# A change to a kernel

A Trainium2 kernel in raw Bass. Each change is traced through the code before it is run; then its result is given, and at the end why.

## The inputs

From the reference program:

~~~python
kernel_name = 'mk_flamingo_gated_d4_seqx_r8_bd17b5'
~~~

The reference program's inputs, by name, type and shape:

~~~text
x: float32 [32, 128, 128]
ctx_1024: float32 [32, 77, 128]
mask_BxSxS2_if1: int32 [32, 128, 77]
g_xattn: float32 [4]
g_ffn: float32 [4]
L0_xattn_W: float32 [128, 256]
L0_xattn_b: float32 [128]
L0_ffn_w_gate: float32 [384, 128]
L0_ffn_w_up: float32 [384, 128]
L0_ffn_w_down: float32 [128, 384]
L1_xattn_in_proj_weight: float32 [384, 128]
L1_xattn_in_proj_bias: float32 [384]
L1_xattn_out_w: float32 [128, 128]
L1_xattn_out_b: float32 [128]
L1_ffn_Wp: float32 [128, 128]
L1_ffn_sim_matrix: float32 [8, 128]
L1_ffn_temperature: float32 []
L1_ffn_W1: float32 [8, 128, 512]
L1_ffn_b1: float32 [8, 512]
L1_ffn_W2: float32 [8, 512, 128]
L1_ffn_b2: float32 [8, 128]
L2_xattn_Wq: float32 [128, 128]
L2_xattn_Wkv: float32 [128, 256]
L2_xattn_Wproj: float32 [128, 128]
L2_xattn_q_gamma: float32 [8]
L2_xattn_k_gamma: float32 [8]
L2_ffn_W1: float32 [128, 512]
L2_ffn_b1: float32 [512]
L2_ffn_quantum_phases: float32 [512]
L2_ffn_quantum_weights_real: float32 [512]
L2_ffn_quantum_weights_imag: float32 [512]
L2_ffn_W2: float32 [512, 128]
L2_ffn_b2: float32 [128]
L3_xattn_Wq: float32 [128, 128]
L3_xattn_Wk: float32 [128, 128]
L3_xattn_Wv: float32 [128, 128]
L3_xattn_Wo: float32 [128, 128]
L3_xattn_bo: float32 [128]
L3_ffn_gate_w: float32 [16, 128]
L3_ffn_Wg: float32 [16, 512, 128]
L3_ffn_Wu: float32 [16, 512, 128]
L3_ffn_Wd: float32 [16, 128, 512]
L3_ffn_Sg: float32 [256, 128]
L3_ffn_Su: float32 [256, 128]
L3_ffn_Sd: float32 [128, 256]
~~~

## The kernel

This version passes the check below. Parts that the changes do not touch are left out, as marked.

~~~python
from contextlib import ExitStack
import concourse.bass as bass
from concourse import mybir
F32 = mybir.dt.float32
BF16 = mybir.dt.bfloat16
I32 = mybir.dt.int32
I16 = mybir.dt.int16
ALU = mybir.AluOpType
ACT = mybir.ActivationFunctionType
X = mybir.AxisListType.X
RMAX = bass.bass_isa.ReduceOp.max
P = 128
D = 128
NT = 32
KEYS = 77
HEADS = 16
HD = D // HEADS
GROUPS = 4
HG = HEADS // GROUPS
NTOK = NT * P
BLK = 512
# ... lines 22 to 33 left out
class Sems:
    def __init__(self, nc, ctx, stage):
        self.nc, self.stage, self.made = nc, stage, []
        ctx.callback(self.clear)
    def one(self, name):
        self.made.append(self.nc.alloc_semaphore(f"{self.stage}_{name}"))
        return self.made[-1]
# ... lines 41 to 45 left out
class Chain:
    def __init__(self, eng, sem):
        self.eng, self.sem, self.n = eng, sem, 0
    def __call__(self, ins):
        ins.then_inc(self.sem, 1)
        self.n += 1
# ... lines 52 to 61 stand in the diff
        self.turned, self.kept = s.one("turned"), s.one("kept")
        self.rows, self.ranked = rows, s.one("ranked")
# ... lines 64 to 71 stand in the diff
        self.rstd = ctx.enter_context(nc.sbuf_tensor(stage + "_rstd", [P, NT], F32))
        self.shift = ctx.enter_context(nc.sbuf_tensor(stage + "_shift", [P, NT], F32))
    def chunk_of(self, b):
        return next(c for c, at in enumerate(self.at) if at.stop >= (b + 1) * TB)
    def stats(self, v, c):
        if self.ready:
            return
# ... lines 79 to 88 stand in the diff
        if not self.ready:
            sc.wait_ge(self.var_ready, at.stop)
        sc.activation(self.rstd[:, at], self.mv[:, at, 1], ACT.Sqrt, bias=self.t["eps_ln"][:]).then_inc(self.rooted, 1)
    def scales(self, v, c):
# ... lines 93 to 96 left out
        if self.rows is not None:
            v.tensor_tensor(self.rstd[:, at], self.rstd[:, at], self.rows[:, at], ALU.mult).then_inc(self.ranked, 1)
            v.wait_ge(self.ranked, c + 1)
        v.scalar_tensor_tensor(self.shift[:, at], self.mv[:, at, 0], -1.0, self.rstd[:, at], ALU.mult, ALU.mult).then_inc(self.scaled, 1)
    def centre(self, eng, e, b):
        eng.wait_ge(self.scaled, self.chunk_of(b) + 1)
        if self.ring and b >= 2:
            eng.wait_ge(self.turned, b - 1)
        for i in range(TB):
            if self.who[i] == e:
                n = b * TB + i
                xb, rstd, shift = self.t["x"][:, n * P:(n + 1) * P], self.rstd[:, n:n + 1], self.shift[:, n:n + 1]
                if e == "act":
                    ins = eng.activation(self.dst(n), xb, ACT.Identity, scale=rstd, bias=shift)
                else:
                    ins = eng.tensor_scalar(self.dst(n), xb, rstd, shift, ALU.mult, ALU.add)
        ins.then_inc(self.normed[e], 1)
    def turn(self, pe, b):
        for sem in self.normed.values():
            pe.wait_ge(sem, b + 1)
        if b >= self.banks:
            pe.wait_ge(self.kept, b - self.banks + 1)
        for i in range(TB):
            ins = pe.transpose(self.t["ps"][:, self.bank + b % self.banks, i * P:(i + 1) * P], self.dst(b * TB + i), self.t["ident"][:])
        ins.then_inc(self.turned, 1)
    def keep(self, sc, b):
        sc.wait_ge(self.turned, b + 1)
        sc.activation(self.t["xnT"][:, b * BLK:(b + 1) * BLK], self.t["ps"][:, self.bank + b % self.banks, :], ACT.Copy).then_inc(self.kept, 1)
def two_blocks(a):
    return lambda n: a[n // TB % 2][:, n % TB * P:(n % TB + 1) * P]
def concat_linear(nc, t, d):
    WB = 32
    NW = 9 * P // WB
    with ExitStack() as ctx:
        s = Sems(nc, ctx, "l0x")
        norm = Norm(nc, ctx, t, "l0x", s, two_blocks(t["stage"]), ("pool", "pool", "pool", "act"))
# ... lines 133 to 139 left out
        wscale, winv = (ctx.enter_context(nc.sbuf_tensor(f"l0x_{n}", [P, NW], F32)) for n in ("wscale", "winv"))
        ps, w = t["ps"], t["wstat"]
        ctx_sum = ctx.enter_context(nc.sbuf_tensor("l0x_ctx_sum", [P, NT], F32))
        mix = ctx.enter_context(nc.sbuf_tensor("l0x_mix", [P, P], F32))
        block = ctx.enter_context(nc.Block())
        NCH = len(Norm.CHUNKS)
# ... lines 146 to 162 left out
        def _(v):
# ... lines 164 to 174 left out
            def stats(c):
                for b in range(norm.at[c].start // TB, norm.at[c].stop // TB):
                    v.wait_ge(x_here[b], 16)
                norm.stats(v, c)
            stats(0)
            stats(1)
# ... lines 181 to 183 left out
            stats(2)
            norm.scales(v, 2)
            for c in range(3, NCH):
                stats(c)
# ... lines 188 to 210 left out
        def _(pool):
# ... lines 212 to 222 left out
            step(pool.affine_select(out=t["headmask"][:], in_=t["headmask"][:], compare_op=ALU.is_ge, fill=0.0,
                                    base=0, pattern=[[-HD, HEADS]], channel_multiplier=1))
            step(pool.affine_select(out=t["headmask"][:], in_=t["headmask"][:], compare_op=ALU.is_ge, fill=0.0,
                                    base=HD - 1, pattern=[[HD, HEADS]], channel_multiplier=-1))
            norm.centre(pool, "pool", 2)
            step(pool.tensor_scalar(t["blockones"][:].rearrange("p (h d) -> p h d", d=HD),
                                    t["headmask"][:].unsqueeze(2).broadcast_to([P, HEADS, HD]),
# ... lines 230 to 238 left out
            spread = t["to_features"][:].rearrange("p b (h d) -> p b h d", d=HD)
# ... lines 240 to 248 left out
        def _(pe):
# ... lines 250 to 254 left out
            def linears(b):
# ... lines 256 to 260 left out
                for i in range(TB):
                    n = b * TB + i
                    dst = ps[:, 2 + b % 4, i * P:(i + 1) * P]
                    pe.matmul(dst, t["xnT"][:, n * P:(n + 1) * P], w[:, 0:128], start=True, stop=False)
                    ins = pe.matmul(dst, t["ident"][:, n:n + 1].broadcast_to([P, P]), mix[:], start=False, stop=True)
# ... lines 266 to 293 left out
def norm_project(nc, t, d, layer, bias_qk=False, row_any=None):
    CH = 8
    NCH = NT // CH
    with ExitStack() as ctx:
        s = Sems(nc, ctx, layer + "np")
        stat, var_ready, rooted, recip, ranked, scaled, normed = (
            s.one("stat"), s.one("var_ready"), s.one("rooted"), s.one("recip"), s.one("ranked"),
            s.one("scaled"), s.one("normed"))
        turned, kept, q_made, q_kept = s.one("turned"), s.one("kept"), s.one("q_made"), s.one("q_kept")
        ps, w = t["ps"], t["wstat"]
        st = ctx.enter_context(nc.sbuf_tensor(layer + "_np_st", [P, NT, 6], F32))
        mv = ctx.enter_context(nc.sbuf_tensor(layer + "_np_mv", [P, NT, 2], F32))
        rstd = ctx.enter_context(nc.sbuf_tensor(layer + "_np_rstd", [P, NT], F32))
        shift = ctx.enter_context(nc.sbuf_tensor(layer + "_np_shift", [P, NT], F32))
        xn = [ctx.enter_context(nc.sbuf_tensor(f"{layer}_np_xn{p}", [P, BLK], F32)) for p in range(2)]
        block = ctx.enter_context(nc.Block())
        @block.vector
        def _(v):
            def stats(c):
                for n in range(c * CH, (c + 1) * CH):
                    v.bn_stats(st[:, n, :], t["x"][:, n * P:(n + 1) * P]).then_inc(stat, 1)
                for n in range(c * CH, (c + 1) * CH):
                    v.wait_ge(stat, n + 1)
                    v.bn_aggr(mv[:, n, :], st[:, n, :]).then_inc(var_ready, 1)
            def scales(c):
# ... lines 319 to 325 left out
                v.scalar_tensor_tensor(shift[:, at], mv[:, at, 0], -1.0, rstd[:, at], ALU.mult, ALU.mult).then_inc(scaled, 1)
            stats(0)
            for c in range(NCH):
                if c + 1 < NCH:
                    stats(c + 1)
# ... lines 331 to 362 left out
        def _(sc):
            bias = lambda i: dict(bias=t["cols"][:, i:i + 1]) if bias_qk else {}
            fn = ACT.Identity if bias_qk else ACT.Copy
            def root(c):
                at = slice(c * CH, (c + 1) * CH)
                sc.wait_ge(var_ready, (c + 1) * CH)
                sc.activation(rstd[:, at], mv[:, at, 1], ACT.Sqrt, bias=t["eps_ln"][:]).then_inc(rooted, 1)
# ... lines 370 to 383 left out
def load_keys(sp, t, kT, j, came):
    n = KV_TILES
    for h in range(HEADS):
        rows = slice(HD * h, HD * h + HD)
        sp.dma_start(t["kblk"][j % 2][rows, :, h % HG, :], kT[rows, j * n * KEYS:(j + 1) * n * KEYS].rearrange("p (n k) -> p n k", k=KEYS)).then_inc(came, 16)
def load_values(sp, t, vall, j, came):
    n = KV_TILES
    for c, row, key, many in V_RUNS:
# ... lines 392 to 398 stand in the diff
    MV = KV_TILES
    F1 = KEYS // 2
    F2 = F1 // 2
    TURN = (0, 1, 6)
    with ExitStack() as ctx:
        s = Sems(nc, ctx, layer)
        loads, k_here, v_here = s.one("loads"), s.two("k_here"), s.two("v_here")
        scored, first_maxed, maxed, first_shifted, shifted, exped, summed, recip = (
            s.one("scored"), s.one("first_maxed"), s.one("maxed"), s.one("first_shifted"), s.one("shifted"),
            s.one("exped"), s.one("summed"), s.one("recip"))
        folded_once, last_kept, folded = s.one("folded_once"), s.one("last_kept"), s.one("folded")
        widened, share_turned, both_kept, row_made, row_ready, out_kept = (
            s.one("widened"), s.one("share_turned"), s.one("both_kept"), s.one("row_made"), s.one("row_ready"), s.one("out_kept"))
        turned, turned_kept, heads_made, heads_kept, out_made, residual = (
# ... lines 413 to 419 stand in the diff
            return [ctx.enter_context(nc.sbuf_tensor(f"{layer}_{name}{p}", shape, F32)) for p in range(n)]
        kblk, vpad = t["kblk"], t["vpad"]
        prob = sbs("prob", [P, HEADS, KEYS], 4)
        pt, oT, both = sbs("pt", [L, PIECES, GROUPS, P], 2), sbs("oT", [P, P], 2), sbs("both", [P, 2 * P], 2)
        rden, rowmax, rowsum = sbs("rden", [P, HEADS], 2), sbs("rowmax", [P, HEADS], 2), sbs("rowsum", [P, HEADS], 2)
        half, gated, wide = sbs("half", [P, HEADS, F1 + 1], 2), sbs("gated", [P, D], 2), sbs("wide", [P, HEADS, HD], 2)
        bias_rows = sbs("bias_rows", [P, D], 1)[0] if bias_out else None
# ... lines 427 to 429 left out
        FIRST, LAST = slice(0, GROUPS - 1), slice(GROUPS - 1, GROUPS)
        def piece(g, c):
            return slice(GK * g + L * c, GK * g + min(L * c + L, GK))
        def by_group(a):
            return a[:].rearrange("p (b h) -> p b h", h=HG)
        @block.sync
        def _(sp):
            if bias_out:
                sp.dma_start(bias_rows[:], d[f"{layer}_bo"].partition_broadcast(P)).then_inc(loads, 16)
# ... lines 439 to 443 left out
            if router is not None:
                sp.dma_start(t["route_vec"][:], d[f"{router}_vec"]).then_inc(router_here, 16)
                sp.dma_start(w[:, 0:256], d[f"{router}_proj"]).then_inc(router_here, 16)
                sp.dma_start(t["route_temp"][:, 0:1], d[f"{router}_temp"].partition_broadcast(P)).then_inc(router_here, 16)
                sp.wait_ge(router_here, 48)
        @block.gpsimd
        def _(pool):
            def fold_once(n):
                pool.wait_ge(exped, n + 1)
                if n >= 2:
                    pool.wait_ge(summed, n - 1)
                pool.tensor_tensor(half[n % 2][:, :, 1:F1 + 1], prob[n % 4][:, :, 0:F1], prob[n % 4][:, :, F1:2 * F1], ALU.add).then_inc(folded_once, 1)
                pool.tensor_copy(half[n % 2][:, :, 0:1], prob[n % 4][:, :, KEYS - 1:KEYS]).then_inc(last_kept, 1)
            def fold_again(n):
# ... lines 458 to 469 left out
            def add(n):
                pool.wait_ge(out_kept, n + 1)
                if bias_out:
# ... lines 473 to 475 left out
            for k in range(NT + 2):
# ... lines 477 to 481 left out
                if bias_out and k < NT:
# ... lines 483 to 486 left out
        def _(pe):
            def score(n):
                j = n // MV
                if n % MV == 0 and j >= 2:
                    pe.wait_ge(k_here[j % 2], 16 * HEADS * (j // 2))
                if masked:
                    for part, done in ((FIRST, first_shifted), (LAST, shifted)):
                        if n >= 1:
                            pe.wait_ge(done, n)
                        for g in range(GROUPS)[part]:
                            pe.matmul(ps[:, 2 + g, 0:GK].rearrange("p (h k) -> p h k", k=KEYS), t["identb"][:],
                                      t["maskall"][:, n * KEYS:(n + 1) * KEYS].unsqueeze(1).broadcast_to([P, HG, KEYS]), start=True, stop=False)
                elif n >= 1:
                    pe.wait_ge(shifted, n)
                for g in range(GROUPS):
                    rows = slice(32 * g, 32 * g + 32)
                    ins = pe.matmul(ps[:, 2 + g, 0:GK], t["xnT"][rows, n * P:(n + 1) * P],
                                    kblk[j % 2][rows, n % MV, :, :].rearrange("p h k -> p (h k)"), start=not masked, stop=True,
                                    tile_position=(32 * g, 0))
                ins.then_inc(scored, 1)
            def turn(n):
                pe.wait_ge(exped, n + 1)
                weights = prob[n % 4][:].rearrange("p h k -> p (h k)")
                for c in range(PIECES):
                    if n >= 1:
                        pe.wait_ge(turned_kept, PIECES * (n - 1) + c + 1)
                    for g in range(GROUPS):
# ... lines 514 to 519 left out
            def weigh(n):
# ... lines 521 to 527 left out
                if n == 0 and bias_v:
                    pe.wait_ge(row_ready, 1)
                own = vpad[j % 2][:, :, n % MV, :].rearrange("k c (f g) -> k c g f", g=GROUPS)
                for c in range(PIECES):
                    pe.wait_ge(turned_kept, PIECES * n + c + 1)
                    rows = min(L, GK - L * c)
                    for g in range(GROUPS):
                        ins = pe.matmul(ps[32 * g:32 * g + 32, 7, 0:P], own[0:rows, c, g, :], pt[n % 2][0:rows, c, g, :],
# ... lines 536 to 542 left out
            if bias_v:
# ... lines 544 to 546 left out
            for k in range(NT + 2):
# ... lines 548 to 552 left out
                    turn_share(k - 1)
                if k < NT:
                    turn(k)
                if k + AHEAD < NT:
                    score(k + AHEAD)
        @block.scalar
        def _(sc):
            def exponent(n):
                sc.wait_ge(shifted, n + 1)
                sc.activation(prob[n % 4][:], prob[n % 4][:], ACT.Exp, scale=scale).then_inc(exped, 1)
            def keep_turned(n):
                if n >= 2:
                    sc.wait_ge(heads_made, n - 1)
                for c in range(PIECES):
                    rows = min(L, GK - L * c)
                    sc.wait_ge(turned, PIECES * n + c + 1)
                    sc.activation(pt[n % 2][0:rows, c, :, :].rearrange("k g q -> k (g q)"), ps[0:rows, TURN[c], :], ACT.Copy).then_inc(turned_kept, 1)
            def widen(n):
# ... lines 571 to 573 left out
                sc.activation(wide[n % 2][:], rden[n % 2][:].unsqueeze(2).broadcast_to([P, HEADS, HD]), ACT.Copy).then_inc(widened, 1)
            def keep_heads(n):
                sc.wait_ge(heads_made, n + 1)
                sc.wait_ge(share_turned, n + 1)
                if n >= 2:
                    sc.wait_ge(heads_kept, n - 1)
                sc.activation(both[n % 2][:], OT_SHARE, ACT.Copy).then_inc(both_kept, 1)
            def keep_out(n):
                sc.wait_ge(out_made, n + 1)
                if n >= 2:
                    sc.wait_ge(residual, n - 1)
                sc.activation(gated[n % 2][:], OUT, ACT.Copy, scale=t["gate"][:, gate_at:gate_at + 1]).then_inc(out_kept, 1)
            exponent(0)
# ... lines 587 to 595 stand in the diff
                    exponent(k + 1)
                if k + 1 == NT:
                    sc.activation(t["root_first"][:], t["eps_ln"][:], ACT.Sqrt).then_inc(root_warm, 1)
        @block.vector
        def _(v):
            def largest(n, part, done):
                v.wait_ge(scored, n + 1)
                v.tensor_reduce(by_group(rowmax[n % 2])[:, part, :], scores[:, part, :, :], X, ALU.max).then_inc(done, 1)
            def shift(n, part, known, done):
                v.wait_ge(known, n + 1)
                many = part.stop - part.start
                v.tensor_tensor(prob[n % 4][:].rearrange("p (b h) k -> p b h k", h=HG)[:, part, :, :], scores[:, part, :, :],
                                by_group(rowmax[n % 2])[:, part, :].unsqueeze(3).broadcast_to([P, many, HG, KEYS]), ALU.subtract).then_inc(done, 1)
            def raw_weights(n):
# ... lines 610 to 615 left out
                shift(n, FIRST, first_maxed, first_shifted)
# ... lines 617 to 621 left out
            def invert(n):
                if n >= 2:
                    v.wait_ge(widened, n - 1)
                v.wait_ge(summed, n + 1)
# ... lines 626 to 637 stand in the diff
                if bias_v:
                    v.wait_ge(row_made, 1)
                    v.tensor_tensor(bias_rows[:], bias_rows[:], ROW, ALU.add).then_inc(row_ready, 1)
                    v.wait_ge(row_ready, 1)
                v.tensor_scalar(bias_rows[:], bias_rows[:], t["gate"][:, gate_at:gate_at + 1], None, ALU.mult).then_inc(bias_scaled, 1)
            for k in range(NT + 3):
                if k + 1 < NT:
                    raw_weights(k + 1)
                if k >= 3:
# ... lines 647 to 653 stand in the diff
def quantised_ffn(nc, t, d, gate_at, later):
    KB = 352
    NK = NT * KEYS // KB
    C = 3
# ... lines 658 to 661 left out
    with ExitStack() as ctx:
        s = Sems(nc, ctx, "l0f")
        norm = Norm(nc, ctx, t, "l0f", s, two_blocks(t["stage"]), ("pool", "pool", "pool", "act"))
# ... lines 665 to 670 left out
        after = Norm(nc, ctx, t, "l0f_after", Sems(nc, ctx, "l0f_after"), two_blocks(t["stage"]), ("pool", "pool", "pool", "act"), bank=4, chunks=(TB,) * NBLK, like=norm)
        q_made, q_kept = s.one("q_made"), s.one("q_kept")
        ps, wraw, wT = t["ps"], t["l0f_wraw"], t["l0f_wT"]
        def sb(name, shape, dt=F32):
            return ctx.enter_context(nc.sbuf_tensor("l0f_" + name, shape, dt))
# ... lines 676 to 684 left out
        NCH = len(Norm.CHUNKS)
# ... lines 686 to 697 left out
        def _(sp):
# ... lines 699 to 707 left out
            sp.wait_ge(k_first, 2 * 16 * HEADS)
            sp.wait_ge(v_first, 2 * 16 * len(V_RUNS))
        @block.vector
        def _(v):
# ... lines 712 to 766 left out
            norm.stats(v, 0)
            for c in range(NCH):
                if c + 1 < NCH:
                    norm.stats(v, c + 1)
# ... lines 771 to 837 left out
        def _(sc):
# ... lines 839 to 844 left out
            def sigmoid(j):
                sc.wait_ge(gate_q, j + 1)
                sc.activation(at(gate, j), qg(j), ACT.Sigmoid, scale=col(GATE, 2)).then_inc(sig_made, 1)
            def round_sigmoid(j):
                sc.wait_ge(sig_made, j + 1)
                sc.activation(whole(j), at(gate, j), ACT.Copy, scale=65536.0).then_inc(sig_whole, 1)
# ... lines 851 to 873 left out
            for j in range(NBLK):
                sc.activation(qu(j), at(up, j), ACT.Copy, scale=col(UP, 3)).then_inc(up_q, 1)
            sc.wait_ge(scales, 4)
            for j in range(NBLK - BY_ACT, NBLK):
                sc.activation(qg(j), at(gate, j), ACT.Copy, scale=col(H, 3)).then_inc(h_q_act, 1)
# ... lines 879 to 906 left out
        def _(pe):
# ... lines 908 to 914 left out
            def product(first, j):
                for c in range(C):
                    ins = pe.matmul(ps[:, 3 * (j % 2) + c, :], wT[:, (first + c) * P:(first + c + 1) * P], t["xnT"][:, j * BLK:(j + 1) * BLK], start=True, stop=True)
# ... lines 918 to 982 left out
            query(NBLK - 2)
            query(NBLK - 1)
def route_scores(nc, t, d, stage, E, norm):
# ... lines 986 to 992 stand in the diff
            s.one("vec_kept"), s.one("both_made"), s.one("both_kept"))
        made, squared, out, norms_ready, reset_step = s.one("made"), s.one("squared"), s.one("out"), s.one("norms_ready"), s.one("reset_step")
        ps, w = t["ps"], t["wstat"]
# ... lines 996 to 999 left out
        raw = ctx.enter_context(nc.sbuf_tensor(stage + "_route_raw", [P, NT, E], F32))
        vec, temp = t["route_vec"], t["route_temp"]
        vsq = ctx.enter_context(nc.sbuf_tensor(stage + "_route_vsq", [E, P], F32))
        vecT = ctx.enter_context(nc.sbuf_tensor(stage + "_route_vecT", [P, E], F32))
        vn = ctx.enter_context(nc.sbuf_tensor(stage + "_route_vn", [E, 1], F32))
        norms = ctx.enter_context(nc.sbuf_tensor(stage + "_route_norms", [P, NT], F32))
        block = ctx.enter_context(nc.Block())
        NCH = len(Norm.CHUNKS)
# ... lines 1008 to 1018 left out
        def _(pe):
            def routes(b):
# ... lines 1021 to 1025 left out
                pe.wait_ge(ln.kept, b + 1)
# ... lines 1027 to 1035 left out
            ln.turn(pe, 0)
# ... lines 1037 to 1039 left out
            ln.turn(pe, 1)
            for b in range(NBLK):
                routes(b)
                if b + 2 < NBLK:
                    ln.turn(pe, b + 2)
        @block.scalar
        def _(sc):
# ... lines 1047 to 1051 left out
            ln.root(sc, 0)
# ... lines 1053 to 1055 left out
            ln.root(sc, 1)
            for b in range(NBLK):
                if "act" in ln.normed:
                    ln.centre(sc, "act", b)
                if b >= 1:
                    ln.keep(sc, b - 1)
                    if norm and b >= 2:
                        squares(b - 2)
                c = ln.chunk_of(b) + 2
                if (b == 0 or ln.chunk_of(b) != ln.chunk_of(b - 1)) and c < NCH:
                    ln.root(sc, c)
            ln.keep(sc, NBLK - 1)
# ... lines 1068 to 1073 left out
        def _(pool):
            for b in range(NBLK):
                ln.centre(pool, "pool", b)
# ... lines 1077 to 1080 left out
        def _(v):
            step = Chain(v, steps)
            def take(b):
                v.wait_ge(made, b + 1)
                if norm:
                    v.wait_ge(squared, TB * (b + 1))
                src = ps[:, 2 + b % DEPTH * BANKS:2 + b % DEPTH * BANKS + BANKS, 0:PER * M].rearrange("p b (i m) -> p b i m", m=M)[:, :, :, M - E:M]
# ... lines 1088 to 1095 stand in the diff
                step(v.reciprocal(vn[:], vn[:]))
                v.tensor_scalar(vec[:], vec[:], vn[:], None, ALU.mult).then_inc(vec_ready, 1)
                ln.centre(v, "dve", 0)
                ln.scales(v, 1)
# ... lines 1100 to 1107 stand in the diff
                ln.centre(v, "dve", 0)
                ln.scales(v, 1)
                ln.centre(v, "dve", 1)
            for c in range(2, NCH):
                ln.scales(v, c)
                ln.centre(v, "dve", 2 * c - 2)
                ln.centre(v, "dve", 2 * c - 1)
# ... lines 1115 to 1125 left out
def top_two(nc, t, E, gate_at):
    with ExitStack() as ctx:
        s = Sems(nc, ctx, "top2")
        steps, rank_ready, shifted, exp_ready = s.one("steps"), s.one("rank_ready"), s.one("shifted"), s.one("exp_ready")
        def sb(name, shape):
            return ctx.enter_context(nc.sbuf_tensor("top2_" + name, shape, F32))
        rank, work, best = (sb(n, [P, NT, E]) for n in ("rank", "work", "best"))
        one, two = t["hots"]
        v1, v2, first, p1, p2 = (sb(n, [P, NT]) for n in ("v1", "v2", "first", "p1", "p2"))
# ... lines 1135 to 1141 left out
        def _(v):
            step = Chain(v, steps)
            def pick(a, top, hot):
# ... lines 1145 to 1147 left out
                step(v.tensor_reduce(first[:], work[:], X, ALU.max))
                step(v.tensor_tensor(hot[:], rank[:], wide(first), ALU.is_equal))
# ... lines 1150 to 1157 left out
            step(v.tensor_scalar(p1[:], p1[:], t["gate"][:, gate_at:gate_at + 1], None, ALU.mult))
# ... lines 1159 to 1162 left out
        def _(sc):
            sc.wait_ge(shifted, 1)
            sc.activation(p2[:], p2[:], ACT.Exp).then_inc(exp_ready, 1)
def token_layer(nc, u, d, E, K, gate_at, out):
# ... lines 1167 to 1172 left out
    HOTS = [(0, 1), (1, QE)] + [(a, a + QE) for a in range(QE, E, QE)]
# ... lines 1174 to 1180 left out
    with ExitStack() as ctx:
        s = Sems(nc, ctx, "topk")
        steps, shifted, exp_ready, probs_ready, seg_turned, counted, summed, spread_ready, spread = (
            s.one("steps"), s.one("shifted"), s.one("exp_ready"), s.one("probs_ready"), s.one("seg_turned"), s.one("counted"),
            s.one("summed"), s.one("spread_ready"), s.one("spread"))
# ... lines 1186 to 1198 left out
        def sb(name, shape, dt=F32):
            return ctx.enter_context(nc.sbuf_tensor("topk_" + name, shape, dt))
        def sbs(name, shape, n, dt=F32):
            return [sb(f"{name}{p}", shape, dt) for p in range(n)]
        score, reset, rows = sb("score", [P, E, NT]), u["reset"], u["own_rows"]
# ... lines 1204 to 1229 left out
        ps, ident = u["ps"], u["ident"]
        gate = u["gate"][:, gate_at:gate_at + 1]
# ... lines 1232 to 1241 left out
        weights = rows[:, :, D:D + E].rearrange("p n e -> p e n")
        mask_e = u["to_heads"][:, P - HEADS:P]
# ... lines 1244 to 1250 left out
        def _(sp):
            sp.wait_ge(weighed, 1)
            sp.dma_start(u["rows"].rearrange("(p n) f -> p n f", p=P), rows[:]).then_inc(rows_stored, 16)
# ... lines 1254 to 1266 left out
        def _(pool):
# ... lines 1268 to 1299 left out
            def load_rows(g):
                for i in range(TB):
                    pool.indirect_dma_start(out=xg[g % R][:, i, :], out_offset=None, in_=u["rows"], in_offset=spot(g, i)).then_inc(row_came[g % R], 16)
# ... lines 1303 to 1328 left out
        def _(sc):
            sc.wait_ge(shifted, 1)
            sc.activation(score[:], score[:], ACT.Exp).then_inc(exp_ready, 1)
# ... lines 1332 to 1341 left out
            def keep_out(b):
# ... lines 1343 to 1345 left out
                sc.activation(shared[b % 2][:], ps[:, 2 + b % 2, :], ACT.Copy, scale=gate).then_inc(out_kept, 1)
# ... lines 1347 to 1360 left out
            def number(k):
                first, end = HOTS[k]
# ... lines 1363 to 1366 left out
                sc.activation(hi_num[q % 2][:, at, 0, :, :], hi_hot[:, at, :, :], ACT.Copy, scale=token[:]).then_inc(hi_token_ready, 1)
# ... lines 1368 to 1404 left out
        def _(pe):
# ... lines 1406 to 1442 left out
            pe.matmul(ps[:, 1, 0:2 * E], u["ones"][:], parts[:].rearrange("p i e -> p (i e)"), start=True, stop=True).then_inc(spread, 1)
# ... lines 1444 to 1538 left out
        def _(v):
# ... lines 1540 to 1573 left out
            v.wait_ge(spread, 1)
# ... lines 1575 to 1609 left out
            def high_hot(k):
                first, end = HOTS[k]
# ... lines 1612 to 1667 left out
def slot_lists(nc, u, stage, E, NG, two_choices):
    RW = D
# ... lines 1670 to 1674 left out
    with ExitStack() as ctx:
# ... lines 1676 to 1681 left out
        def sb(name, shape, dt=F32):
            return ctx.enter_context(nc.sbuf_tensor(f"{stage}_slots_{name}", shape, dt))
        rows, zero = u["own_rows"], sb("zero", [P, RW])
# ... lines 1685 to 1695 left out
        many, upto, first = sb("many", [P, 2, E]), sb("upto", [P, 2, E]), sb("first", [P, 2, E])
# ... lines 1697 to 1700 left out
        ps = u["ps"]
# ... lines 1702 to 1721 left out
        def _(sp):
            by_tile = lambda a: a.rearrange("(n p) f -> p n f", p=P)
            sp.wait_ge(iotas, 1)
            sp.dma_start(by_tile(u["rows"][NTOK:NTOK + BLK, :]), zero[:].unsqueeze(1).broadcast_to([P, TB, RW])).then_inc(stored, 16)
            sp.dma_start(by_tile(u["rows"][0:NTOK, :]), rows[:]).then_inc(stored, 16)
# ... lines 1727 to 1814 left out
def chosen_experts(nc, u, d, stage, E, NG, C, behind):
# ... lines 1816 to 1829 left out
    with ExitStack() as ctx:
# ... lines 1831 to 1835 left out
        ps = u["ps"]
        def sbs(name, shape, n):
            return [ctx.enter_context(nc.sbuf_tensor(f"{stage}_g_{name}{p}", shape, F32)) for p in range(n)]
# ... lines 1839 to 1845 left out
        def rows(g):
# ... lines 1847 to 1894 left out
        def _(pe):
# ... lines 1896 to 1902 left out
            def up(g):
                pe.wait_ge(x_kept, g + 1)
                pe.wait_ge(up_came[g % W], 16 * (g // W + 1))
                for c in range(C):
                    if g >= 1:
                        pe.wait_ge(acted, C * (g - 1) + c + 1)
                    pe.matmul(ps[:, c, 0:rows(g)], wu[g % W][:, c * P:(c + 1) * P], xgT[g % 2][:, 0:rows(g)], start=True, stop=True).then_inc(made, 1)
# ... lines 1910 to 1928 left out
        def _(sc):
            def keep(g):
# ... lines 1931 to 1933 left out
                sc.activation(xgT[g % 2][:, 0:rows(g)], ps[:, 6 + g % 2, 0:rows(g)], ACT.Copy).then_inc(x_kept, 1)
            def gelu(g, c):
# ... lines 1936 to 1940 left out
                sc.activation(h[g % 2][:, c, 0:rows(g)], ps[:, c, 0:rows(g)], ACT.Gelu, bias=wd[g % W][:, C * P + c:C * P + c + 1]).then_inc(acted, 1)
# ... lines 1942 to 1970 left out
def combine_project(nc, t, d, layer, later):
# ... lines 1972 to 1974 left out
    with ExitStack() as ctx:
        s = Sems(nc, ctx, layer + "c")
        halved, added, stat, var_ready, rooted, recip, scaled, normed, turned, kept = (
# ... lines 1978 to 1988 left out
        ps, w = t["ps"], t["wstat"]
        def sbs(name, shape, n):
            return [ctx.enter_context(nc.sbuf_tensor(f"{layer}_c_{name}{p}", shape, F32)) for p in range(n)]
        yg, xn, qsq, qn = sbs("yg", [P, 2, D], R), sbs("xn", [P, BLK], 2), sbs("qsq", [P, BLK], 2), sbs("qn", [P, BLK], 2)
        st, mv, rstd, shift = sbs("st", [P, NT, 6], 1)[0], sbs("mv", [P, NT, 2], 1)[0], sbs("rstd", [P, NT], 1)[0], sbs("shift", [P, NT], 1)[0]
# ... lines 1994 to 2002 left out
        def _(sp):
# ... lines 2004 to 2012 left out
            sp.wait_ge(k_first, 2 * 16 * HEADS)
# ... lines 2014 to 2025 left out
        def _(pe):
# ... lines 2027 to 2030 left out
            def key_sum(c):
                pe.wait_ge(k_squared, c + 1)
                first = P - HEADS - HEADS * c
                pe.matmul(ps[:, 7, 0:KB], to_heads[:, first:first + P], ksq[c % 2][:], start=(c == 0), stop=(c == NK - 1)).then_inc(k_summed, 1)
# ... lines 2035 to 2101 left out
        def _(sc):
# ... lines 2103 to 2111 left out
            def root(b):
                sc.wait_ge(var_ready, TB * (b + 1))
                sc.activation(rstd[:, at(b)], mv[:, at(b), 1], ACT.Sqrt, bias=t["eps_ln"][:]).then_inc(rooted, 1)
            def centre(b):
# ... lines 2116 to 2118 left out
                for i, n in enumerate(tiles(b)):
                    ins = sc.activation(xn[b % 2][:, i * P:(i + 1) * P], t["x"][:, cols(n)], ACT.Identity, scale=rstd[:, n:n + 1], bias=shift[:, n:n + 1])
# ... lines 2121 to 2129 left out
            def root_query(b):
                sc.wait_ge(q_summed, b + 1)
                sc.activation(qsum[:, at(b), :], qsum[:, at(b), :], ACT.Sqrt, scale=1.0 / HD, bias=t["eps"][:]).then_inc(q_rooted, 1)
            def keep_query(b):
                sc.wait_ge(q_turned, b + 1)
                sc.activation(t["xnT"][:, b * BLK:(b + 1) * BLK], ps[:, 4, :], ACT.Copy, scale=gamma_q).then_inc(q_kept, 1)
# ... lines 2136 to 2163 left out
        def _(v):
# ... lines 2165 to 2173 left out
            def stats(b):
                for n in tiles(b):
                    v.wait_ge(added, n + 1)
                    v.bn_stats(st[:, n, :], t["x"][:, cols(n)]).then_inc(stat, 1)
                for n in tiles(b):
                    v.wait_ge(stat, n + 1)
                    v.bn_aggr(mv[:, n, :], st[:, n, :]).then_inc(var_ready, 1)
            def scales(b):
# ... lines 2182 to 2184 left out
                v.scalar_tensor_tensor(shift[:, at(b)], mv[:, at(b), 0], -1.0, rstd[:, at(b)], ALU.mult, ALU.mult).then_inc(scaled, 1)
            def sum_query(b):
                v.wait_ge(q_squared, b + 1)
                v.tensor_reduce(qsum[:, at(b), :], qsq[b % 2][:].rearrange("p (n h d) -> p n h d", h=HEADS, d=HD), X, ALU.add).then_inc(q_summed, 1)
            def norm_query(b):
# ... lines 2190 to 2194 left out
                v.tensor_tensor(qn[b % 2][:].rearrange("p (h d) -> p h d", d=HD), ps[:, 2 + b % 2, :].rearrange("p (h d) -> p h d", d=HD),
                                qsum[:, at(b), :].rearrange("p n h -> p (n h)").unsqueeze(2).broadcast_to([P, TB * HEADS, HD]), ALU.mult).then_inc(q_normed, 1)
# ... lines 2197 to 2204 left out
            for b in range(NBLK):
                add(b)
                stats(b)
# ... lines 2208 to 2218 left out
def sine_ffn(nc, t, d, stage, gate_at, w_later):
    C = 4
    K = NBLK * C
    BACK = 9
    RING = 8
# ... lines 2224 to 2230 stand in the diff
        k_first, v_first = s.one("k_first"), s.one("v_first")
        loads, steps, phase_ready, angles, sines, amp_ready = (
            s.one("loads"), s.one("steps"), s.one("phase_ready"), s.one("angles"), s.one("sines"), s.one("amp_ready"))
        made, acted, rounded, angled, sined, combined, done_act, done_vec = (
            s.one(n) for n in ("made", "acted", "rounded", "angled", "sined", "combined", "done_act", "done_vec"))
        down_made, residual, gb_ready, biased = s.one("down_made"), s.one("residual"), s.one("gb_ready"), s.one("biased")
        ps = t["ps"]
        def sbs(name, shape, n):
            return [ctx.enter_context(nc.sbuf_tensor(f"{stage}_sb_{name}{p}", shape, F32)) for p in range(n)]
# ... lines 2240 to 2245 left out
        NCH = len(Norm.CHUNKS)
# ... lines 2247 to 2249 left out
        def _(sp):
# ... lines 2251 to 2256 left out
            sp.wait_ge(k_first, 2 * 16 * HEADS)
# ... lines 2258 to 2300 left out
        def _(sc):
            def angle(k):
# ... lines 2303 to 2306 left out
                sc.activation(ga[k % RING][:], ps[:, k % UP, :], ACT.Identity, scale=0.1 * INV_2PI, bias=t["phase"][:, c:c + 1]).then_inc(acted, 1)
            def sine(k):
                c = k % C
                sc.wait_ge(angled, k + 1)
                sc.activation(sn[c][:], sn[c][:], ACT.Sin, scale=TWO_PI).then_inc(sined, 1)
# ... lines 2312 to 2326 left out
            sc.activation(sc2[:], turns[:], ACT.Sin, scale=TWO_PI).then_inc(sines, 1)
# ... lines 2328 to 2348 left out
        def _(pool):
# ... lines 2350 to 2361 left out
            pool.tensor_scalar(gb[:], b2[:], t["gate"][:, gate_at:gate_at + 1], None, ALU.mult).then_inc(gb_ready, 1)
# ... lines 2363 to 2374 left out
        def _(v):
# ... lines 2376 to 2411 left out
            def add(b):
# ... lines 2413 to 2415 left out
                v.scalar_tensor_tensor(xb, ps[:, 6 + b % 2, :], t["gate"][:, gate_at:gate_at + 1], xb, ALU.mult, ALU.add).then_inc(residual, 1)
# ... lines 2417 to 2421 left out
            norm.stats(v, 0)
            norm.stats(v, 1)
# ... lines 2424 to 2426 left out
            for c in range(2, NCH):
                norm.stats(v, c)
# ... lines 2429 to 2457 left out
def build(nc, d, out, stages=range(8)):
    with ExitStack() as ctx:
        t = {}
        def sb(name, shape, dt=F32):
            t[name] = ctx.enter_context(nc.sbuf_tensor(f"sb_{name}", shape, dt))
        def sb2(name, shape, dt=F32):
            t[name] = [ctx.enter_context(nc.sbuf_tensor(f"sb_{name}{p}", shape, dt)) for p in range(2)]
# ... lines 2465 to 2476 left out
        sb("headmask", [P, HEADS])
        sb("blockones", [P, P])
        sb("groupmask", [P, HG])
        sb("to_heads", [P, 2 * P - HEADS])
# ... lines 2481 to 2483 left out
        sb("small", [P, 256])
        sb("eps", [P, 1])
        sb("phase", [P, 4])
# ... lines 2487 to 2492 stand in the diff
        sb("route_vec", [8, P])
        sb("route_temp", [P, 2])
        sb("row", [1, 2 * D])
        sb2("stage", [P, BLK])
        sb2("maski", [P, 8 * KEYS], I32)
        t["ps"] = ctx.enter_context(nc.psum_tensor("ps", [P, 8, 512], F32))
        def keys_and_values(own, layer):
            return (own.enter_context(nc.sbuf_tensor(layer + "_kT", [P, NT * KEYS], F32)),
                    own.enter_context(nc.sbuf_tensor(layer + "_vall", [KEYS, NT * P], F32)))
        def attention_stage(layer, gate_at, prepare, **k):
            with ExitStack() as own:
                u = dict(t)
                u["kT"], u["vall"] = keys_and_values(own, layer)
                prepare(u)
                attention(nc, u, d, layer, gate_at, **k)
        def token_choice():
            with ExitStack() as own:
                u = dict(t)
                E = 16
                def sb(name, shape, dt=F32):
                    return own.enter_context(nc.sbuf_tensor(f"l3f_route_{name}", shape, dt))
# ... lines 2514 to 2516 left out
                u["rows"] = nc.dram_tensor("l3f_rows", (NTOK, D + E), F32).ap()
                route_scores(nc, u, d, "l3f", E, False)
                token_layer(nc, u, d, E, BLK, 7, out)
        def routed(stage, E, NG, select, norm, experts, two_choices=False):
            with ExitStack() as own:
                u = dict(t)
                def sb(name, shape, dt=F32):
                    return own.enter_context(nc.sbuf_tensor(f"{stage}_route_{name}", shape, dt))
                RW = D if two_choices else D + E
# ... lines 2526 to 2528 left out
                u["rows"] = nc.dram_tensor(stage + "_rows", (NTOK + BLK, RW), F32).ap()
# ... lines 2530 to 2539 left out
        with ExitStack() as own:
            u = dict(t)
            u["l0f_up"] = own.enter_context(nc.sbuf_tensor("sb_l0f_up", [P, 3 * NTOK], F32))
            u["kT"], u["vall"] = u["l0f_up"][:, 0:NT * KEYS], u["l0f_up"][0:KEYS, NT * KEYS:NT * KEYS + NT * P]
            behind = NT * KEYS + NT * P
            k_at, v_at = behind, behind + 2 * KV_TILES * HG * KEYS
            n_k, n_v = KV_TILES * HG * KEYS, 3 * KV_TILES * P
            u["kblk"] = [u["l0f_up"][:, k_at + p * n_k:k_at + (p + 1) * n_k].rearrange("p (n h k) -> p n h k", n=KV_TILES, k=KEYS) for p in range(2)]
            u["vpad"] = [u["l0f_up"][0:V_PIECE, v_at + p * n_v:v_at + (p + 1) * n_v].rearrange("p (c n f) -> p c n f", c=3, f=P) for p in range(2)]
            with ExitStack() as weights:
                for name in ("l0f_wraw", "l0f_wT"):
                    u[name] = weights.enter_context(nc.sbuf_tensor(f"sb_{name}", [P, 9 * P], F32))
# ... lines 2552 to 2555 left out
            if 2 in stages:
                attention(nc, u, d, "l1x", 1, bias_v=True, bias_out=True, router="l1f")
        with ExitStack() as held:
            t["maskall"] = held.enter_context(nc.sbuf_tensor("l3x_maskall", [P, NT * KEYS], BF16))
# ... lines 2560 to 2564 left out
            t["kT_later"], t["vall_later"] = keys_and_values(held, "l3x")
            t["kblk"] = [held.enter_context(nc.sbuf_tensor(f"sb_kblk{p}", [P, KV_TILES, HG, KEYS], F32)) for p in range(2)]
            t["vpad"] = [held.enter_context(nc.sbuf_tensor(f"sb_vpad{p}", [V_PIECE, 3, KV_TILES, P], F32)) for p in range(2)]
            t["w_later"] = held.enter_context(nc.sbuf_tensor("l3x_w", [P, 512], F32))
            if 4 in stages:
                attention_stage("l2x", 2, lambda u: combine_project(nc, u, d, "l2x", "l3x"))
            if 5 in stages:
                sine_ffn(nc, t, d, "l2f", 6, t["w_later"])
# ... lines 2573 to 2579 stand in the diff
    import numpy as np
    a = {k: np.asarray(v) for k, v in i.items()}
    f = {}
    f["x"] = a["x"].transpose(1, 0, 2).reshape(P, NT * D)
# ... lines 2584 to 2589 left out
    by_head = np.arange(D).reshape(GROUPS, HG, HD).transpose(1, 2, 0).reshape(D)
# ... lines 2591 to 2594 left out
    f["l2x_gamma"] = np.stack([np.tile(a["L2_xattn_q_gamma"], HEADS), np.tile(a["L2_xattn_k_gamma"], HEADS)], 1)
    f["l3x_W"] = np.concatenate([a["L3_xattn_Wq"].T, a["L3_xattn_Wk"].T, a["L3_xattn_Wv"].T[:, by_head], a["L3_xattn_Wo"].T], 1)
    f["l3x_bo"] = a["L3_xattn_bo"]
    def rows(w):
# ... lines 2599 to 2604 left out
    f["l0f_W"] = np.concatenate([rows(up[None])[0], rows(gate[None])[0], down], 1)
    f["l1f_proj"], f["l1f_vec"], f["l1f_temp"] = np.concatenate([a["L1_ffn_Wp"], a["L1_ffn_Wp"].T], 1), a["L1_ffn_sim_matrix"], a["L1_ffn_temperature"].reshape(1)
    b2 = np.broadcast_to(a["L1_ffn_b2"][:, None], (8, P, D))
    f["l1f_W"] = np.concatenate([a["L1_ffn_W1"], rows(a["L1_ffn_W2"]), column(a["L1_ffn_b1"]), b2], 2)
    f["l2f_W"] = np.concatenate([a["L2_ffn_W1"][None], rows(a["L2_ffn_W2"][None]), column(a["L2_ffn_b1"][None])], 2)
# ... lines 2610 to 2613 left out
    f["l3f_W"] = np.concatenate([turn(a["L3_ffn_Wg"]), turn(a["L3_ffn_Wu"]), rows(turn(a["L3_ffn_Wd"]))], 2)
    f["l3s_W"] = np.concatenate([turn(a["L3_ffn_Sg"][None]), turn(a["L3_ffn_Su"][None]), rows(turn(a["L3_ffn_Sd"][None]))], 2)
# ... lines 2616 to 2626 left out
~~~

## The check

Each version is built for the chip and then run in the instruction-level simulator with its race detector on. The run must end, and the outputs must be finite and agree with the reference within bounds. A version can fail by a data race, a semaphore race, a deadlock, NaN or inf, wrong values, a read of memory that it has not written, or a refusal by the build. The simulator fills memory that was never written with NaN and refuses most reads of bytes that still belong to an earlier tile. The race detector takes semaphore waits and drains, with what follows from them, as order. Queue order serves between TensorE's matmuls and transposes, except in the row-tile case below; on another engine it does not order a compute instruction's write after an earlier compute instruction's read, whatever the distance. It also counts as data races, when nothing orders them, two engines on one PSUM bank and 32-partition quadrant, reads included; two matmuls from different row tiles of one tiling mode into one bank and quadrant; and two Pool instructions in which different Q7 cores both read or both write the same 16 partitions, the cores being counted from each operand's start partition. A wait on an engine's compute instruction covers its earlier compute instructions. Most reads of SBUF or PSUM bytes last written under another tensor's name are refused, padding included.

## Change 1, to the kernel above

~~~diff
--- before.py
+++ after.py
@@ -52,10 +52,10 @@
         self.eng.wait_ge(self.sem, self.n)
 class Norm:
     CHUNKS = (4, 4, 8, 8, 8)
-    def __init__(self, nc, ctx, t, stage, s, dst, who, bank=0, ring=True, banks=2, chunks=CHUNKS, like=None, ready=False, rows=None):
+    def __init__(self, nc, ctx, t, stage, s, dst, who, bank=0, ring=True, banks=2, chunks=CHUNKS, like=None, ready=False, rows=None, spread=False):
         self.t, self.dst, self.who, self.bank, self.ring, self.banks = t, dst, who, bank, ring, banks
         self.at = [slice(sum(chunks[:c]), sum(chunks[:c + 1])) for c in range(len(chunks))]
-        self.ready = ready
+        self.ready, self.spread = ready, spread
         self.stat, self.var_ready, self.rooted, self.recip, self.scaled = (
             s.one("stat"), s.one("var_ready"), s.one("rooted"), s.one("recip"), s.one("scaled"))
         self.normed = {e: s.one(f"normed_{e}") for e in sorted(set(who))}
@@ -64,8 +64,8 @@
         if like is not None:
             self.st, self.mv, self.rstd, self.shift = like.st, like.mv, like.rstd, like.shift
             return
-        if ready:
-            self.mv = t["mv"]
+        if ready or spread:
+            self.st, self.mv = t["st"], t["mv"]
         else:
             self.st = ctx.enter_context(nc.sbuf_tensor(stage + "_st", [P, NT, 6], F32))
             self.mv = ctx.enter_context(nc.sbuf_tensor(stage + "_mv", [P, NT, 2], F32))
@@ -79,10 +79,12 @@
         at = self.at[c]
         self.tiles(v, at.start, at.stop)
     def tiles(self, v, first, last):
+        if not self.spread:
+            for n in range(first, last):
+                v.bn_stats(self.st[:, n, :], self.t["x"][:, n * P:(n + 1) * P]).then_inc(self.stat, 1)
         for n in range(first, last):
-            v.bn_stats(self.st[:, n, :], self.t["x"][:, n * P:(n + 1) * P]).then_inc(self.stat, 1)
-        for n in range(first, last):
-            v.wait_ge(self.stat, n + 1)
+            if not self.spread:
+                v.wait_ge(self.stat, n + 1)
             v.bn_aggr(self.mv[:, n, :], self.st[:, n, :]).then_inc(self.var_ready, 1)
     def root(self, sc, c):
         at = self.at[c]
@@ -392,7 +394,7 @@
         i = (V_PIECE * c + row) // KEYS
         src = vall[key:key + many, j * n * P:(j + 1) * n * P].rearrange("k (n f) -> k n f", f=P)
         sp.dma_start(t["vpad"][j % 2][row:row + many, c, :, 32 * i:32 * i + 32], src[:, :, 32 * i:32 * i + 32]).then_inc(came, 16)
-def attention(nc, t, d, layer, gate_at, bias_v=False, bias_out=False, masked=False, router=None):
+def attention(nc, t, d, layer, gate_at, bias_v=False, bias_out=False, masked=False, router=None, join=False):
     AHEAD = 2
     GK = HG * KEYS
     PIECES, L = 3, V_PIECE
@@ -413,7 +415,7 @@
             s.one("turned"), s.one("turned_kept"), s.one("heads_made"), s.one("heads_kept"), s.one("out_made"), s.one("residual"))
         bias_scaled, biased = s.one("bias_scaled"), s.one("biased")
         root_warm, router_here = s.one("root_warm"), s.one("router_here")
-        stat, var_ready, st = s.one("stat"), s.one("var_ready"), ctx.enter_context(nc.sbuf_tensor(layer + "_st", [P, 2, 6], F32))
+        stat, var_ready = s.one("stat"), s.one("var_ready")
         ps, w = t["ps"], t["wstat"]
         scale = float(HD) ** -0.5
         def sbs(name, shape, n):
@@ -587,9 +589,10 @@
             for k in range(NT + 2):
                 if 1 <= k <= NT:
                     widen(k - 1)
-                    keep_heads(k - 1)
                 if k >= 2:
                     keep_out(k - 2)
+                if 1 <= k <= NT:
+                    keep_heads(k - 1)
                 if k < NT:
                     keep_turned(k)
                 if k + 1 < NT:
@@ -626,12 +629,10 @@
                 v.reciprocal(rden[n % 2][:], rowsum[n % 2][:]).then_inc(recip, 1)
             def spread(n):
                 v.wait_ge(residual, n + 1)
-                if n >= 2:
-                    v.wait_ge(var_ready, n - 1)
-                v.bn_stats(st[:, n % 2, :], t["x"][:, n * P:(n + 1) * P]).then_inc(stat, 1)
+                v.bn_stats(t["st"][:, n, :], t["x"][:, n * P:(n + 1) * P]).then_inc(stat, 1)
             def joined(n):
                 v.wait_ge(stat, n + 1)
-                v.bn_aggr(t["mv"][:, n, :], st[:, n % 2, :]).then_inc(var_ready, 1)
+                v.bn_aggr(t["mv"][:, n, :], t["st"][:, n, :]).then_inc(var_ready, 1)
             raw_weights(0)
             if bias_out:
                 v.wait_ge(loads, 16)
@@ -647,7 +648,7 @@
                     spread(k - 3)
                 if k < NT:
                     total(k)
-                if k >= 3:
+                if join and k >= 3:
                     joined(k - 3)
                 if k < NT:
                     invert(k)
@@ -986,7 +987,7 @@
     with ExitStack() as ctx:
         s = Sems(nc, ctx, stage + "r")
         rows = t["own_rows"]
-        ln = Norm(nc, ctx, t, stage + "r", s, lambda n: rows[:, n, 0:D], ("pool", "pool", "pool", "dve") if norm else ("pool", "pool", "dve", "act"), ring=False, ready=True)
+        ln = Norm(nc, ctx, t, stage + "r", s, lambda n: rows[:, n, 0:D], ("pool", "pool", "pool", "dve") if norm else ("pool", "pool", "dve", "act"), ring=False, ready=not norm, spread=norm)
         shared_here = s.one("shared_here")
         loads, steps, sq_ready, norm_ready, vec_ready, vec_turned, vec_kept, both_made, both_kept = (
             s.one("loads"), s.one("steps"), s.one("sq_ready"), s.one("norm_ready"), s.one("vec_ready"), s.one("vec_turned"),
@@ -1088,8 +1089,10 @@
                 dst = raw if norm else t["scores"]
                 v.tensor_copy(dst[:, b * TB:(b + 1) * TB, :].rearrange("p (b i) e -> p b i e", b=BANKS), src).then_inc(out, 1)
             if norm:
+                ln.stats(v, 0)
                 step(v.tensor_tensor(vsq[:], vec[:], vec[:], ALU.mult))
                 v.tensor_reduce(vn[:], vsq[:], X, ALU.add).then_inc(sq_ready, 1)
+                ln.stats(v, 1)
                 ln.scales(v, 0)
                 v.wait_ge(norm_ready, 1)
                 step(v.tensor_scalar(vn[:], vn[:], 1e-12, None, ALU.max))
@@ -1100,8 +1103,11 @@
                 v.wait_ge(vec_turned, 1)
                 v.tensor_copy(vecT[:], ps[:, 6, 0:E]).then_inc(vec_kept, 1)
                 ln.centre(v, "dve", 1)
+                ln.stats(v, 2)
                 v.wait_ge(both_made, 1)
                 v.tensor_copy(w[:, 256:256 + E], ps[:, 7, 0:E]).then_inc(both_kept, 1)
+                ln.stats(v, 3)
+                ln.stats(v, 4)
                 step(v.reciprocal(temp[:, 1:2], temp[:, 0:1]))
             else:
                 ln.scales(v, 0)
@@ -2224,7 +2230,7 @@
     UP = 5
     with ExitStack() as ctx:
         s = Sems(nc, ctx, stage)
-        norm = Norm(nc, ctx, t, stage, s, two_blocks(t["stage"]), ("pool", "pool", "pool", "act"), bank=5, banks=1, ready=True)
+        norm = Norm(nc, ctx, t, stage, s, two_blocks(t["stage"]), ("pool", "pool", "pool", "act"), bank=5, banks=1, spread=True)
         after = Norm(nc, ctx, t, stage + "_after", Sems(nc, ctx, stage + "_after"), lambda n: t["xc"][:, n * P:(n + 1) * P], ("pool", "pool", "act", "dve"),
                      ring=False, chunks=(5 * TB, TB, TB, TB), rows=t["row_any"])
         q_made, q_kept = s.one("q_made"), s.one("q_kept")
@@ -2487,6 +2493,7 @@
         sb("amp", [P, 4])
         sb("row_any", [P, NT])
         sb("mv", [P, NT, 2])
+        sb("st", [P, NT, 6])
         sb("wstat", [P, 512])
         sb("cols", [P, 16])
         sb("root_first", [P, 1])
@@ -2573,7 +2580,7 @@
             if 6 in stages:
                 u = dict(t)
                 u["kT"], u["vall"], u["wstat"] = t["kT_later"], t["vall_later"], t["w_later"]
-                attention(nc, u, d, "l3x", 3, bias_out=True, masked=True)
+                attention(nc, u, d, "l3x", 3, bias_out=True, masked=True, join=True)
         if 7 in stages:
             token_choice()
 def laid_out(i):
~~~

### Trace

1. Inventory of the diff.
- `Norm` gains `spread`. With `ready or spread` it takes `t["st"]` and `t["mv"]`, and with `spread` `tiles` skips `bn_stats` and the `stat` wait.
- `attention` gains `join`, drops its own `st` [P,2,6], and `spread(n)` writes `t["st"][:, n, :]`. `joined` runs only with `join`.
- The ScalarE loop moves `keep_out(k - 2)` ahead of `keep_heads(k - 1)`. This touches PSUM regions OUT and OT_SHARE and semaphores `out_made`, `out_kept`, `both_kept`.
- `route_scores` uses `ready=not norm, spread=norm` and adds five `ln.stats` calls on VectorE.
- `sine_ffn` changes `ready=True` to `spread=True`.
- `build` adds `sb("st", [P, NT, 6])`. The l3x attention gets `join=True`.

2. Who writes `t["st"]` before it is read? `spread(k - 3)` runs for k=3..34, so n=0..31 and all 32 slots are written in l1x and again in l2x. `route_scores` with `norm` and `sine_ffn` read them under the same tensor name. The last `bn_stats` (n=31) has no wait inside its block. The reader is in a later `nc.Block()`. The passing code already carried `mv` from VectorE to ScalarE across that boundary with the `var_ready` wait skipped under `ready`, so the block end gives the order.

3. Does l3x still supply `mv`? `join=True` runs `joined(n)`: `v.wait_ge(stat, n + 1)` and then `bn_aggr` from slot n. `token_choice` calls `route_scores(..., False)`, so `ready=True` reads a written `mv`. The l0x result is not needed, because the l0f `Norm` has its own `st` and `mv`.

4. The removed WAR wait `v.wait_ge(var_ready, n - 1)` protected slot n%2. Slots are now n itself: 0, 1, ..., 31, with no reuse. The dropped `stat` wait of `joined` also covered earlier VectorE work, but for k<32 `invert(k)` waits `summed >= k+1`, issued after `spread(k-3)`. For k=32..34 only `spread` remains of these steps, each on its own slot.

5. Counts of `var_ready` in the new `Norm`: chunks 4, 4, 8, 8, 8 give 4, 8, 16, 24, 32. `root(c)` now waits `at.stop` with the same values, since `ready` is false. The scales that read `mv[:, at, 0]` follow the root that waited for these counts; the wait on `rooted` in `scales` is among the left-out lines.

6. Can `route_scores` deadlock? VectorE issues stats(0), the squares, `sq_ready`, stats(1), then scales(0). Roots 0 and 1 need 4 and 8, both supplied before scales(0). At b=0 ScalarE runs root(2), needing 16. VectorE reaches stats(2) after `norm_ready`, `vec_turned` and centre 1, which need roots 0 and 1 only. Root(3) at b=1 needs 24, supplied after `both_made`, a TensorE product. Root(4) at b=2 needs 32, supplied right after. No cycle appears in the printed lines. In `sine_ffn` the calls `norm.stats(v, 0)`, `(v, 1)` and c=2..4 already stand and now do work.

7. Space: `st` adds 32*6*4 = 768 bytes per partition, and attention gives back 48. The growth is small and the full total cannot be formed.

8. Now the ScalarE reorder. Question: does `keep_out(k-2)` still read OUT while TensorE leaves its bank alone? Bank use: scores take `ps[:, 2 + g, 0:GK]`, banks 2 to 5. `TURN = (0, 1, 6)` reads all 512 columns of banks 0, 1 and 6. `weigh` writes `ps[32 * g:32 * g + 32, 7, 0:P]`. `both` is [P, 2*P] and is copied from OT_SHARE, so the heads and their turned share sit in bank 7. The definitions of OUT and ROW are left out. The full banks 0, 1, 6 offer no room, and the spare columns of banks 2 to 5 would share a bank with VectorE's score reads. Bank 7 has columns 256 to 511 free, which fits OUT and ROW exactly, so OUT is most likely in bank 7.

9. The old trip at k=5: `widen(4)`, then `keep_heads(4)` with `sc.wait_ge(heads_made, 5)` and `sc.wait_ge(share_turned, 5)`, then `keep_out(3)`. Those two waits placed the OUT read after TensorE's `weigh(4)` and `turn_share(4)`. In the new trip `widen(4)` is followed by `keep_out(3)`, which waits only `out_made >= 4` and `residual >= 2`.

10. Where does TensorE make output 3? Its loop runs k=0..33, and `turn_share(k - 1)` stands just before `turn(k)` and `score(k + 2)`. The output product call is in the left-out lines ahead of `turn_share(k - 1)`; with 34 trips it is most naturally n=k-2. So `out_made` reaches 4 at k=5 before `turn_share(4)` writes the share half of bank 7. Once it does, ScalarE may read OUT while `turn_share(4)` writes.

11. Might an unseen wait in `turn_share(4)` close this? A wait for `out_kept >= 4` is impossible in the passing code: there `keep_out(3)` came after `keep_heads(4)`, which waited for `share_turned >= 5`, and the two would have blocked each other. Its evident input wait is `widened >= 5`, and that increment comes before `keep_out(3)` in both versions, so it says nothing about the OUT read. The same argument excludes such a wait in `weigh(4)`.

12. First and last trips: at k=2 `keep_out(0)` meets `turn_share(1)`, the first pair. At k=32 `keep_out(30)` meets `turn_share(31)`. At k=33 there is no share. The columns are disjoint, but the Trainium skill's PSUM page states that a TensorE write and a ScalarE read on one bank and quadrant collide whatever the columns, and both operands span all four quadrants.

13. Does the reorder deadlock? `keep_out(k-2)` needs an output product built on `both_kept` from trip k-1, already issued, and `residual` for `add(k-4)`, whose `out_kept` is older. `turn_share` needs `widen(k-1)`, still first. No cycle results.

14. Weighing: the statistics move closes in steps 2 to 6, and the count and space checks raise nothing. The surviving fault is the lost order between the OUT read and the share turn in bank 7, first possible in l0x attention at k=2. It rests on the inferred place of OUT and on the left-out TensorE lines. The forecast is a PSUM bank race.

Verdict before the run: it fails with a data race (chance of passing: 27 in 100).

### Result

The version failed with a data race.

~~~text
PsumBankConflict: PSUM bank conflict (core 0): Activation READ(ps) and the earlier PE WRITE(ps) both use PSUM bank 7, partitions 0-31, and nothing orders them: the earlier instruction is PE instruction #435 and engine Activation is only synchronized with PE instructions through #434.
Prior Instruction I-2514 :  PE Matmult wait:S[l1x_widened]>=2 out=[dt.float32@ps_set+3712:[[4096, 128], [1, 128]]] in=[dt.float32@sb_ident_set:[[128, 128], [1, 128]], dt.float32@l1x_wide1_set:[[128, 128], [1, 128]]] start_tensor_calc=True stop_tensor_calc=True is_transpose=True tile_size=(128, 128) tile_position=(0, 0)  update:S[l1x_share_turned]++1
Current Instruction I-3838 : ACT Activation wait:S[l1x_out_made]>=1 out=[dt.float32@l1x_gated0_set:[[128, 128], [1, 128]]] in=[dt.float32@ps_set+3840:[[4096, 128], [1, 128]], 0, dt.float32@sb_gate_set+1:[[8, 128], [1, 1]], 0] func=ActivationFunctionType.Copy  update:S[l1x_out_kept]++1
~~~

## Trying a fix

Steps 9 to 12 found this fault at `k == 2`: PE #435 is `turn_share(1)`, waiting `l1x_widened>=2`, and I-3838 is `keep_out(0)`, waiting `out_made>=1`, which covers only #434. The OUT read needs `share_turned`; adding that wait in `keep_out` preserves the new order.

~~~diff
--- before.py
+++ after.py
@@ -583,4 +583,6 @@
             def keep_out(n):
                 sc.wait_ge(out_made, n + 1)
+                if n + 2 <= NT:
+                    sc.wait_ge(share_turned, n + 2)
                 if n >= 2:
                     sc.wait_ge(residual, n - 1)
~~~

For n=0..30 the wait counts shares 0 to n+1, so bank 7 is quiet; n=31 has no later share. `widen(k - 1)` stays ahead, and `keep_heads` already needed the same count, so no new deadlock appears. `weigh(k)` still waits for `turned_kept`, issued after the OUT read. No space is added. The remaining risk is a hidden fault in the left-out PE order or the moved statistics, which looks small. Chance of passing: 86 in 100.

The patched version passed the check.

The run confirms that waiting until `share_turned` reaches n + 2, which is the share of tile n + 1, orders each OUT read that a share turn could meet; the patched version was not run on a chip. The patch cures the fault and keeps `keep_out` ahead of `keep_heads`. The OUT read again waits for the share turn of k - 1, as it did before the change; the two may not overlap in bank 7. That the same wait also covers the write of `weigh(k - 1)` to bank 7 rests on the left-out order of TensorE's calls and on the pass. The statistics move passed along with it, but no run tested that hunk alone.

## Why change 1 failed

The deciding rule is in the check and in the Trainium skill's PSUM page: a TensorE write and a ScalarE read in one bank and quadrant collide even on disjoint columns. Before the change, the `share_turned` wait in `keep_heads(k - 1)` stood ahead of the OUT read. The page measured this pairing raising `PSUM_COLLISION`, with colliding reads mostly returning wrong data. A chip would be harmed whenever the two overlap in time (not run).

The trace in hindsight. Steps 9 to 12 decided it: the lost `share_turned` wait, first possible at k=2.
Step 14 is false in "first possible in l0x attention at k=2". The printed l0x stage is `concat_linear`, and the message names l1x.
Step 8 guessed OUT's bank, since its definition is left out; the message gives bank 7, column 256. Step 10 guessed where the output product sits; the message fits it just before the transpose, but does not name that instruction. Step 11's inferred wait on `widened` is confirmed for tile 1.
The failing run did not test the statistics move. The patched version keeps that move and passed.

To carry over. When instructions on one engine are reordered, list the waits each one supplied to those after it. Then check whether an access that now stands ahead of such a wait shares a PSUM bank and quadrant with another engine's access that only that wait covered.
